# Interleaving the softmax-denominator matmuls with the score and weighted-context matmuls in the cross-attention loop

A Trainium2 kernel in raw Bass, reviewed for correctness before it was run.

## The reference

~~~python
import numpy as np
import jax
import jax.numpy as jnp
def _softmax(x, axis=-1):
    return jax.nn.softmax(x, axis=axis)
def _gelu(x):
    return jax.nn.gelu(x, approximate=True)
def _silu(x):
    return jax.nn.silu(x)
def _sigmoid(x):
    return jax.nn.sigmoid(x)
def _layernorm(x, axis=-1, eps=1e-05):
    m = jnp.mean(x, axis=axis, keepdims=True)
    v = jnp.var(x, axis=axis, keepdims=True)
    return (x - m) / jnp.sqrt(v + eps)
def _scatter_add(tgt, idx, src, axis=0):
    return tgt.at[idx].add(src)
def _segment_sum(src, seg, n):
    return jax.ops.segment_sum(src, seg, n)
kernel_name = 'mk_perceiver_d1_seqx_r4_888383'
def setup_inputs(seed: int=0):
    np.random.seed(seed)
    _w = jnp.asarray
    def _rec_inputs():
        import jax
        import jax.numpy as jnp
        _rk = jax.random.key(seed)
        x = -0.0003929 + 0.9999 * jax.random.normal(jax.random.fold_in(_rk, 1), (8, 64, 512), jnp.float32)
        _lenS = 64 - jax.random.randint(jax.random.fold_in(_rk, 7), (8,), 0, max(1, 64 // 4) + 1, jnp.int32)
        _lenS2 = 1601 - jax.random.randint(jax.random.fold_in(_rk, 8), (8,), 0, max(1, 1601 // 4) + 1, jnp.int32)
        _ctx_1024P = jax.random.normal(jax.random.fold_in(_rk, 11), (8, 16, 256), jnp.float32)
        _ctx_1024c = jax.random.dirichlet(jax.random.fold_in(_rk, 511), 0.3 * jnp.ones((16,), jnp.float32), (8, 1601))
        _ctx_1024t = jnp.einsum('bsk,bkd->bsd', _ctx_1024c, _ctx_1024P)
        _ctx_1024t = _ctx_1024t * jax.lax.rsqrt(jnp.mean(jnp.square(_ctx_1024t)) + 1e-12) * 0.953939
        ctx_1024 = 0.000227908 + 0.99994 * (_ctx_1024t + 0.3 * jax.random.normal(jax.random.fold_in(_rk, 611), (8, 1601, 256), jnp.float32))
        return (x, ctx_1024)
    x, ctx_1024 = _rec_inputs()
    def _L0_xattn_setup():
        import jax, jax.numpy as jnp
        import numpy as np
        EPS = 1e-05
        def rmsnorm(x, g, eps=EPS):
            var = jnp.mean(jnp.square(x), axis=-1, keepdims=True)
            return x * jax.lax.rsqrt(var + eps) * g
        key = jax.random.key(seed)
        ks = jax.random.split(key, 8)
        B, Sq, Skv = (2, 1024, 128)
        dim, cdim, H, D = (512, 256, 16, 128)
        inner = H * D
        s = lambda f: 1.0 / np.sqrt(f)
        return {'hidden_states': jax.random.normal(ks[0], (B, Sq, dim), jnp.float32), 'encoder_hidden_states': jax.random.normal(ks[1], (B, Skv, cdim), jnp.float32), 'Wq': jax.random.normal(ks[2], (dim, inner), jnp.float32) * s(dim), 'Wk': jax.random.normal(ks[3], (cdim, inner), jnp.float32) * s(cdim), 'Wv': jax.random.normal(ks[4], (cdim, inner), jnp.float32) * s(cdim), 'Wo': jax.random.normal(ks[5], (inner, dim), jnp.float32) * s(inner), 'gq': jnp.ones((D,), jnp.float32), 'gk': jnp.ones((D,), jnp.float32)}
    _L0_xattn_all = _L0_xattn_setup()
    _L0_xattn_in = {k: v for k, v in _L0_xattn_all.items() if k in ('Wq', 'Wk', 'Wv', 'Wo', 'gq', 'gk')}
    del _L0_xattn_all
    def _L0_attn_setup():
        import jax, jax.numpy as jnp
        import numpy as np
        B, T, C = (2, 512, 512)
        N_HEAD = 16
        key = jax.random.key(seed)
        k1, k2, k3 = jax.random.split(key, 3)
        scale = 1.0 / np.sqrt(C)
        return {'x': jax.random.normal(k1, (B, T, C), dtype=jnp.float32), 'w_attn': jax.random.normal(k2, (C, 3 * C), dtype=jnp.float32) * scale, 'b_attn': jnp.zeros((3 * C,), dtype=jnp.float32), 'w_proj': jax.random.normal(k3, (C, C), dtype=jnp.float32) * scale, 'b_proj': jnp.zeros((C,), dtype=jnp.float32)}
    _L0_attn_all = _L0_attn_setup()
    _L0_attn_in = {k: v for k, v in _L0_attn_all.items() if k in ('w_attn', 'b_attn', 'w_proj', 'b_proj')}
    del _L0_attn_all
    def _L0_ffn_setup():
        import jax, jax.numpy as jnp
        import numpy as np
        GROUP_SIZE = 64
        def ternary_quant(w_fp32, g=GROUP_SIZE):
            w = w_fp32.astype(jnp.bfloat16)
            w_g = w.reshape(-1, g)
            scale = jnp.clip(jnp.mean(jnp.abs(w_g), axis=-1, keepdims=True), 1e-08, None)
            q = jnp.clip(jnp.round(w_g / scale), -1, 1)
            w_hat = (q * scale).reshape(w.shape)
            return w + jax.lax.stop_gradient(w_hat - w)
        def rms_norm(x):
            eps = jnp.finfo(x.dtype).eps.astype(jnp.float32)
            xf = x.astype(jnp.float32)
            inv = jax.lax.rsqrt(jnp.mean(xf * xf, axis=-1, keepdims=True) + eps)
            return (xf * inv).astype(x.dtype)
        key = jax.random.key(seed)
        k1, k2, k3 = jax.random.split(key, 3)
        B, S, D = (2, 512, 512)
        H = 4 * D
        x = jax.random.normal(k1, (B, S, D), dtype=jnp.float32).astype(jnp.bfloat16)
        w_gate_up = jax.random.normal(k2, (2 * H, D), dtype=jnp.float32) * 0.02
        w_proj = jax.random.normal(k3, (D, H), dtype=jnp.float32) * 0.02
        return {'x': x, 'w_gate_up': w_gate_up, 'w_proj': w_proj}
    _L0_ffn_all = _L0_ffn_setup()
    _L0_ffn_in = {k: v for k, v in _L0_ffn_all.items() if k in ('w_gate_up', 'w_proj')}
    del _L0_ffn_all
    return {'x': x, 'ctx_1024': ctx_1024, 'L0_xattn_Wq': _L0_xattn_in['Wq'], 'L0_xattn_Wk': _L0_xattn_in['Wk'], 'L0_xattn_Wv': _L0_xattn_in['Wv'], 'L0_xattn_Wo': _L0_xattn_in['Wo'], 'L0_xattn_gq': _L0_xattn_in['gq'], 'L0_xattn_gk': _L0_xattn_in['gk'], 'L0_attn_w_attn': _L0_attn_in['w_attn'], 'L0_attn_b_attn': _L0_attn_in['b_attn'], 'L0_attn_w_proj': _L0_attn_in['w_proj'], 'L0_attn_b_proj': _L0_attn_in['b_proj'], 'L0_ffn_w_gate_up': _L0_ffn_in['w_gate_up'], 'L0_ffn_w_proj': _L0_ffn_in['w_proj']}
def reference(x, ctx_1024, L0_xattn_Wq, L0_xattn_Wk, L0_xattn_Wv, L0_xattn_Wo, L0_xattn_gq, L0_xattn_gk, L0_attn_w_attn, L0_attn_b_attn, L0_attn_w_proj, L0_attn_b_proj, L0_ffn_w_gate_up, L0_ffn_w_proj):
    import jax
    import jax.numpy as jnp
    def _L0_xattn_ref(hidden_states, encoder_hidden_states, Wq, Wk, Wv, Wo, gq, gk):
        import jax, jax.numpy as jnp
        import numpy as np
        EPS = 1e-05
        def rmsnorm(x, g, eps=EPS):
            var = jnp.mean(jnp.square(x), axis=-1, keepdims=True)
            return x * jax.lax.rsqrt(var + eps) * g
        B, Sq, _ = hidden_states.shape
        Skv = encoder_hidden_states.shape[1]
        D = gq.shape[0]
        H = Wq.shape[1] // D
        scale = 1.0 / np.sqrt(D)
        q = (hidden_states @ Wq).reshape(B, Sq, H, D)
        k = (encoder_hidden_states @ Wk).reshape(B, Skv, H, D)
        v = (encoder_hidden_states @ Wv).reshape(B, Skv, H, D)
        q = rmsnorm(q, gq)
        k = rmsnorm(k, gk)
        scores = jnp.einsum('bqhd,bkhd->bhqk', q, k) * scale
        attn = jax.nn.softmax(scores, axis=-1)
        out = jnp.einsum('bhqk,bkhd->bqhd', attn, v)
        out = out.reshape(B, Sq, H * D)
        return out @ Wo
    def _L0_attn_ref(x, w_attn, b_attn, w_proj, b_proj):
        import jax, jax.numpy as jnp
        import numpy as np
        B, T, C = (2, 512, 512)
        N_HEAD = 16
        Bb, Tt, Cc = x.shape
        hd = Cc // N_HEAD
        qkv = x @ w_attn + b_attn
        q, k, v = jnp.split(qkv, 3, axis=-1)
        def heads(t):
            return t.reshape(Bb, Tt, N_HEAD, hd).transpose(0, 2, 1, 3)
        q, k, v = (heads(q), heads(k), heads(v))
        att = jnp.einsum('bhqd,bhkd->bhqk', q, k) * hd ** (-0.5)
        causal = jnp.tril(jnp.ones((Tt, Tt), dtype=bool))
        att = jnp.where(causal[None, None], att, -jnp.inf)
        att = jax.nn.softmax(att, axis=-1)
        out = jnp.einsum('bhqk,bhkd->bhqd', att, v)
        out = out.transpose(0, 2, 1, 3).reshape(Bb, Tt, Cc)
        return out @ w_proj + b_proj
    def _L0_ffn_ref(x, w_gate_up, w_proj):
        import jax, jax.numpy as jnp
        import numpy as np
        GROUP_SIZE = 64
        def ternary_quant(w_fp32, g=GROUP_SIZE):
            w = w_fp32.astype(jnp.bfloat16)
            w_g = w.reshape(-1, g)
            scale = jnp.clip(jnp.mean(jnp.abs(w_g), axis=-1, keepdims=True), 1e-08, None)
            q = jnp.clip(jnp.round(w_g / scale), -1, 1)
            w_hat = (q * scale).reshape(w.shape)
            return w + jax.lax.stop_gradient(w_hat - w)
        def rms_norm(x):
            eps = jnp.finfo(x.dtype).eps.astype(jnp.float32)
            xf = x.astype(jnp.float32)
            inv = jax.lax.rsqrt(jnp.mean(xf * xf, axis=-1, keepdims=True) + eps)
            return (xf * inv).astype(x.dtype)
        wq_gu = ternary_quant(w_gate_up)
        gu = jnp.einsum('bsd,hd->bsh', x, wq_gu)
        gate, up = jnp.split(gu, 2, axis=-1)
        h = jax.nn.silu(gate) * up
        hn = rms_norm(h)
        wq_p = ternary_quant(w_proj)
        return jnp.einsum('bsh,dh->bsd', hn, wq_p)
    x = x + _L0_xattn_ref(_layernorm(x, axis=-1), ctx_1024, L0_xattn_Wq, L0_xattn_Wk, L0_xattn_Wv, L0_xattn_Wo, L0_xattn_gq, L0_xattn_gk)
    x = x + _L0_attn_ref(_layernorm(x, axis=-1), L0_attn_w_attn, L0_attn_b_attn, L0_attn_w_proj, L0_attn_b_proj)
    x = x + _L0_ffn_ref(_layernorm(x, axis=-1), L0_ffn_w_gate_up, L0_ffn_w_proj)
    return x
_drawn_inputs = setup_inputs
def setup_inputs(seed=0):
    import zlib
    import numpy as np
    out = dict(_drawn_inputs(seed))
    spreads = {'L0_xattn_gq': (1.0, 0.2),
     'L0_xattn_gk': (1.0, 0.2),
     'L0_attn_b_attn': (0.0, 0.1),
     'L0_attn_b_proj': (0.0, 0.1)}
    factors = {}
    for name, (base, spread) in spreads.items():
        noise = np.random.default_rng([zlib.crc32(name.encode()), seed]).standard_normal(out[name].shape)
        drawn = base * np.exp(spread * noise) if base else spread * noise
        out[name] = jnp.asarray(drawn.astype(out[name].dtype))
    for name, factor in factors.items():
        out[name] = (out[name] * factor).astype(out[name].dtype)
    return out
~~~

## The kernel before

This version passed the check below.

Parts that the change does not touch are left out, as marked.

~~~python
from contextlib import ExitStack
import concourse.bass as bass
import numpy as np
from concourse import mybir
F32 = mybir.dt.float32
F32R = mybir.dt.float32r
BF16 = mybir.dt.bfloat16
ALU = mybir.AluOpType
ACT = mybir.ActivationFunctionType
AX_X = mybir.AxisListType.X
P = 128
BANK = 512
KIB = 1024
class Region:
    def __init__(self, nc, start, end):
        self.nc, self.at, self.end = nc, start, end
    def take(self, name, shape, dt=F32):
        size = int(np.prod(shape[1:])) * mybir.dt.size(dt)
        size = -(-size // 32) * 32
        assert self.at + size <= self.end, (name, self.at, size, self.end)
        t = self.nc.alloc_sbuf_tensor_at(name, shape, dt, offset=self.at)
        self.at += size
        return t
class Engine:
# ... lines 25 to 44 left out
    def last(self):
        return (self.done, self.count, id(self.done)) if self.count else None
class Channel:
    def __init__(self, sem):
        self.sem, self.count = sem, 0
    def last(self):
        return (self.sem, self.count, id(self.sem)) if self.count else None
def perceiver_block(nc, x, ctx, ctxT, wq, wk, wkT, wv, wo, gq, gk, w_attn, b_qk, b_v, w_proj, b_proj,
                    wguT, wpT, out):
    B, TQ, DM = x.shape
    TK, CD = ctx.shape[1], ctx.shape[2]
    HD = gq.shape[0]
    H = wq.shape[1] // HD
    NT = B * TQ
    MT = NT // P
    KD = DM // P
    KC = CD // P
    HQ = H * TQ
    GH = BANK // HD
    NG = H // GH
    TT = -(-TK // P)
    SH = 16
    SD = DM // SH
    FF = wpT.shape[0]
    FT = FF // P
    NJ = FF // BANK
    NQK = 2 * DM // P
    GROUP = 64
    LN_EPS = 1e-5
    FFN_EPS = float(np.finfo(np.float32).eps)
    assert HD == P and HQ == 2 * BANK and TQ * B == BANK and DM == BANK
    with ExitStack() as whole:
        def sem(name):
            return whole.enter_context(nc.semaphore(name))
        PE, DVE, ACTE, POOL, SP = (Engine(sem(f"s_{n}")) for n in ("pe", "dve", "act", "pool", "sp"))
# ... lines 80 to 91 left out
        ps = whole.enter_context(nc.psum_tensor("ps", [P, 8 * BANK], F32))
# ... lines 93 to 95 left out
        qk_dram = nc.dram_tensor("qk_scratch", [B, P, KC * HQ], F32, kind="Internal").ap()
        pc_dram = nc.dram_tensor("pc_scratch", [B, P, KC * HQ], F32, kind="Internal").ap()
        tern_dram = nc.dram_tensor("ternary_scratch", [P, 3 * NJ, 4, BANK], BF16, kind="Internal").ap()
# ... lines 99 to 125 left out
        POOL.wait(m_ones)
        m_ones_col = POOL.do(lambda e: e.memset(ones_col[:], 1.0))
        m_ones_sq = POOL.do(lambda e: e.memset(ones_sq[:], 1.0))
        def passes3(dst, l_hi, l_lo, r_hi, r_lo, first, last):
# ... lines 130 to 190 left out
        k_rstd = keys.take("k_rstd", [P, 2, H])
        fq_raw = keys.take("fq_raw", [P, KC, HQ])
        work = Region(nc, keys_end, top)
        xT_hi = work.take("xT_hi", [P, KD, NT], F32R)
# ... lines 195 to 224 left out
        def split_wkT(g, c):
            half = slice(c * P, (c + 1) * P)
            wkT_split[g, c] = split(wkT_raw[:, g % 2, :, half], wkT_hi[:, :, half], wkT_lo[:, :, half],
                                    [wkT_in[g], fold_done.get((g - 1, c))])
        def wk_piece(i):
            return i // NG, slice(i % NG * BANK, (i % NG + 1) * BANK)
        def load_wk(i):
            k, cols = wk_piece(i)
            SP.wait(*(wk_split[i - 2] if i >= 2 else []))
            wk_in[i] = SP.dma(c_wk[i % 2], wk_raw[:, i % 2], wk_v[:, k, cols])
        def split_wk(i):
# ... lines 236 to 256 left out
        NQT = NG * MT
        Q_BANKS, T_BANKS, F_BANKS = (7, 0, 1), (2, 3), (4, 5, 6)
# ... lines 259 to 310 left out
        def fold(g, c):
# ... lines 312 to 314 left out
            for h in range(GH):
# ... lines 316 to 318 left out
                done = passes3(bank(fb), wkT_hi[:, h, c * P:(c + 1) * P], wkT_lo[:, h, c * P:(c + 1) * P],
                               qT_hi[:, g % 2, h], qT_lo[:, g % 2, h], True, True)
                eng = DVE if h == 0 else ACTE
                eng.wait(done, folded_out[c], first_kept[c])
                a = copy_on(eng, folded[:, c, :, h, :], bank(fb).rearrange("p (b q) -> p b q", b=B))
# ... lines 324 to 330 left out
            folded_out[c] = ACTE.dma(
                c_fold[c], qk_dram[1:B, :, c * HQ + cols.start:c * HQ + cols.stop].rearrange("b p n -> p b n"),
                folded[:, c, 1:B].rearrange("p b h q -> p b (h q)"))
            fold_done[g, c] = done
# ... lines 335 to 369 left out
        RING = 16
        LAG_P = TT + 2
        LAG_AV = TT + 3
        tiles = [(b, t, min(P, TK - t * P)) for b in range(B) for t in range(TT)]
        work = Region(nc, keys_end, top)
        fq_hi = work.take("fq_hi", [P, KC, HQ], F32R)
        fq_lo = work.take("fq_lo", [P, KC, HQ], F32R)
        w_raw = work.take("w_raw", [P, BANK])
        w_abs = work.take("w_abs", [P, BANK], BF16)
# ... lines 379 to 385 left out
        cn_lo = work.take("cn_lo", [P, 2, CD], F32R)
        ring = work.take("ring", [P, RING, HQ])
        p_hi = work.take("p_hi", [P, 2, HQ], F32R)
        p_lo = work.take("p_lo", [P, 2, HQ], F32R)
        run_max = work.take("run_max", [P, HQ])
        col_max = work.take("col_max", [P, 2, HQ])
        run_sum = work.take("run_sum", [P, HQ])
        recip = work.take("recip", [P, HQ])
        rec_col = lasting.take("rec_col", [P, HQ // P])
        pc_out = work.take("pc_out", [P, KC, HQ])
        c_fq, c_cT, c_cn = chans("fq", 1), chans("cT", 3), chans("cn", 3)
        c_pc = chans("pc", 1)
        c_w, c_tern = chans("w", 1), chans("tern", 1)
        S_BANK, AV_BANK = 2, 4
        RMAX = bass.bass_isa.ReduceOp.max
# ... lines 401 to 404 left out
        fq_in, fq_split, fq_used = {}, {}, {}
        k_free = [bank_free[0], bank_free[1]]
        sq_free2 = [[] for _ in range(NG)]
        s_scaled, s_done, r_ready, rstd_read = {}, {}, {}, {}
        maxed, max_ready, subbed, exped, summed, sum_read = {}, {}, {}, {}, {}, {}
        p_used, p_ready, slot_free = {}, {}, {}
        reciprocals_spread = []
        evacuated, pc_stored, diag_ready, scaled_out = {}, {}, {}, {}
        SUB_ON_POOL = ()
# ... lines 414 to 423 left out
            cT_split[s] = split(cT_raw[:, s % 3, :, 0:n], cT_hi[:, s % 2, :, 0:n], cT_lo[:, s % 2, :, 0:n],
                                [cT_in[s], cT_used.get(s - 2)])
        def split_cn(s):
            b, t, n = tiles[s]
            cn_split[s] = split(cn_raw[0:n, s % 3], cn_hi[0:n, s % 2], cn_lo[0:n, s % 2],
                                [cn_in[s], cn_used.get(s - 2)])
        def load_fq(b):
            SP.wait(*[m for ms in fq_split.get(b - 1, []) for m in ms])
            fq_in[b] = SP.dma(c_fq[0], fq_raw[:], qk_dram[b].rearrange("p (k n) -> p k n", k=KC))
        def split_fq(b):
            ready = [fq_in[b], fq_used[b - 1]] if b else first_kept
            fq_split[b] = [split(fq_raw[:, k], fq_hi[:, k], fq_lo[:, k], ready) for k in range(KC)]
        N = len(tiles)
        def ring_slot(s):
            return ring[0:tiles[s][2], s % RING]
        def key_bank(s, g):
            b, t, n = tiles[s]
            kb, cols, i = g % 2, slice(g * BANK, (g + 1) * BANK), s % 2
            PE.wait(*cT_split[s], *wk_ready, *k_free[kb])
            for k in range(KC):
                done = passes3(bank(kb)[0:n], cT_hi[:, i, k, 0:n], cT_lo[:, i, k, 0:n],
                               wk_hi[:, k, cols], wk_lo[:, k, cols], k == 0, k == KC - 1)
            return done
        def key_square(s, g, done):
            n, kb = tiles[s][2], g % 2
            ACTE.wait(done, *sq_free2[g])
            a = ACTE.do(lambda e: e.activation(sq[0:n, g], bank(kb)[0:n], ACT.Square))
            k_free[kb] = [a]
            return a
        def key_sum(s, g, a):
            n = tiles[s][2]
            DVE.wait(a, rstd_read.get(s - 2))
            a = DVE.do(lambda e: e.tensor_reduce(
                k_rstd[0:n, s % 2, g * GH:(g + 1) * GH], sq[0:n, g].rearrange("p (h d) -> p h d", h=GH),
                AX_X, ALU.add))
            sq_free2[g] = [a]
            return a
        def key_rstd(s, sums):
            n = tiles[s][2]
            rs = k_rstd[0:n, s % 2]
            DVE.wait(*sums)
            a = DVE.do(lambda e: e.tensor_scalar(rs, rs, 1.0 / HD, LN_EPS, ALU.mult, ALU.add))
            POOL.wait(a, m_half)
            r_ready[s] = POOL.do(lambda e: e.tensor_tensor(rs, rs, neg_half[0:n, 0:H], ALU.pow))
        def scores(s):
            b, t, n = tiles[s]
            i = s % 2
            PE.wait(*[m for ms in fq_split[b] for m in ms], s_scaled.get(s - 1))
            for half in range(2):
                hh = slice(half * BANK, (half + 1) * BANK)
                for k in range(KC):
                    done = passes3(bank(S_BANK + half)[0:n], cT_hi[:, i, k, 0:n], cT_lo[:, i, k, 0:n],
                                   fq_hi[:, k, hh], fq_lo[:, k, hh], k == 0, k == KC - 1)
            cT_used[s] = s_done[s] = done
            if t == TT - 1:
                fq_used[b] = done
        def scale_scores(s):
            n = tiles[s][2]
            DVE.wait(s_done[s], r_ready[s], *slot_free.get(s - RING, []))
            s_scaled[s] = rstd_read[s] = DVE.do(lambda e: e.tensor_tensor(
                ring_slot(s).rearrange("p (h q) -> p h q", h=H),
                bank(S_BANK, 2)[0:n].rearrange("p (h q) -> p h q", h=H),
                k_rstd[0:n, s % 2].unsqueeze(2).broadcast_to([n, H, TQ]), ALU.mult))
        def track_max(s):
            b, t, n = tiles[s]
            if t == 0:
                return
            if t == 1:
                DVE.wait(s_scaled[s], max_ready.get(b - 1))
                m = DVE.do(lambda e: e.tensor_tensor(run_max[:], ring_slot(s - 1), ring_slot(s), ALU.max))
                maxed[s - 1] = m
            else:
                DVE.wait(s_scaled[s], maxed[s - 1])
                m = DVE.do(lambda e: e.tensor_tensor(run_max[0:n], run_max[0:n], ring_slot(s), ALU.max))
            maxed[s] = m
        def tile_maxima(b):
            POOL.wait(maxed[b * TT + TT - 1], subbed.get(b * TT - TT + TT - 1))
            max_ready[b] = POOL.do(lambda e: e.partition_all_reduce(
                    col_max[:, b % 2], run_max[:], P, RMAX))
        def subtract_max(u):
            b, t, n = tiles[u]
            eng = POOL if t in SUB_ON_POOL else DVE
            eng.wait(max_ready[b], s_scaled[u], maxed[u])
            subbed[u] = eng.do(lambda e: e.tensor_tensor(
                ring_slot(u), ring_slot(u), col_max[0:n, b % 2], ALU.subtract))
        def exponential(u):
            ACTE.wait(subbed[u])
            exped[u] = ACTE.do(lambda e: e.activation(ring_slot(u), ring_slot(u), ACT.Exp))
        def numerator_hi(u):
            n = tiles[u][2]
            ACTE.wait(exped[u], p_used.get(u - 2))
            p_ready[u] = [ACTE.do(lambda e: e.copy(p_hi[0:n, u % 2], ring_slot(u)))]
        def numerator_lo(u):
            n = tiles[u][2]
            DVE.wait(exped[u], *p_ready[u], p_used.get(u - 2))
            p_ready[u].append(DVE.do(lambda e: e.tensor_tensor(
                p_lo[0:n, u % 2], ring_slot(u), p_hi[0:n, u % 2].bitcast(F32), ALU.subtract)))
            slot_free[u] = slot_free.get(u, []) + p_ready[u]
        def track_sum(u):
            b, t, n = tiles[u]
            if t == 0:
                return
            if t == 1:
                POOL.wait(exped[u], exped[u - 1], sum_read.get(b - 1))
                d = POOL.do(lambda e: e.tensor_tensor(run_sum[:], ring_slot(u - 1), ring_slot(u), ALU.add))
                slot_free[u - 1] = slot_free.get(u - 1, []) + [d]
            else:
                POOL.wait(exped[u], summed[u - 1])
                d = POOL.do(lambda e: e.tensor_tensor(run_sum[0:n], run_sum[0:n], ring_slot(u), ALU.add))
            slot_free[u] = slot_free.get(u, []) + [d]
            summed[u] = d
        def denominators(b):
            u = b * TT + TT - 1
            PE.wait(summed[u], m_ones_col, *k_free[0])
            for c in range(HQ // P):
                sum_read[b] = PE.do(lambda e, c=c: e.matmul(
                    bank(0)[:, c:c + 1], run_sum[:, c * P:(c + 1) * P], ones_col[:], start=True, stop=True))
            DVE.wait(sum_read[b])
            a = DVE.do(lambda e: e.reciprocal(rec_col[:], bank(0)[:, 0:HQ // P]))
            k_free[0] = [a]
            DVE.wait(a, m_ident, scaled_out.get(b - 1))
            diag_ready[b] = DVE.do(lambda e: e.tensor_tensor(
                recip[:].rearrange("p (c n) -> p c n", c=HQ // P),
                ident[:].unsqueeze(1).broadcast_to([P, HQ // P, P]),
                rec_col[:].unsqueeze(2).broadcast_to([P, HQ // P, P]), ALU.mult))
        def spread_reciprocals(b):
            copied = []
            for half in range(2):
                PE.wait(diag_ready[b], m_ones_sq, *k_free[half])
                a = PE.do(lambda e, half=half: e.matmul(
                    bank(half), ones_sq[:], recip[:, half * BANK:(half + 1) * BANK], start=True, stop=True))
                copied.append(a)
            for half in range(2):
                ACTE.wait(copied[1])
                a = ACTE.do(lambda e, half=half: e.copy(recip[:, half * BANK:(half + 1) * BANK], bank(half)))
                k_free[half] = [a]
                copied.append(a)
            return copied[2:]
        def normalise_context(b):
            DVE.wait(*spread_reciprocals(b), *evacuated[b])
            a = DVE.do(lambda e: e.tensor_tensor(
                pc_out[:], pc_out[:], recip[:].unsqueeze(1).broadcast_to([P, KC, HQ]), ALU.mult))
            scaled_out[b] = a
            SP.wait(a)
            pc_stored[b] = SP.dma(c_pc[0], pc_dram[b].rearrange("p (k n) -> p k n", k=KC), pc_out[:])
        def normalise_last():
            b, width = B - 1, GH * TQ
            DVE.wait(*reciprocals_spread, p_used[N - 1], pc_stored[b - 1], *keys_over)
            def scale(g):
                cols = slice(g * width, (g + 1) * width)
                dst = pc_raw[g][:, b] if g < 2 else pc_out[:, :, cols]
                pc_scaled.append(DVE.do(lambda e: e.tensor_tensor(
                    dst, bank(AV_BANK, 4).rearrange("p (c n) -> p c n", c=KC)[:, :, cols],
                    recip[:, cols].unsqueeze(1).broadcast_to([P, KC, width]), ALU.mult)))
                if g < 2:
                    pc_in[g].append(pc_scaled[-1])
            return scale
        def weighted_context(v, c2):
            b, t, n = tiles[v]
            PE.wait(*p_ready[v], *cn_split[v])
            if t == 0:
                PE.wait(*evacuated.get(b - 1, []))
            for half in range(2):
                cc = slice(c2 * P, (c2 + 1) * P)
                hh = slice(half * BANK, (half + 1) * BANK)
                dst = bank(AV_BANK + c2 * 2 + half)
                done = passes3(dst, cn_hi[0:n, v % 2, cc], cn_lo[0:n, v % 2, cc],
                               p_hi[0:n, v % 2, hh], p_lo[0:n, v % 2, hh], t == 0, t == TT - 1)
            if c2 == KC - 1:
                p_used[v] = cn_used[v] = done
        def evacuate(v):
            b = tiles[v][0]
            evacuated[b] = []
            for c2, eng in ((0, ACTE), (1, ACTE if b == B - 2 else DVE)):
                eng.wait(p_used[v], pc_stored.get(b - 1))
                src = bank(AV_BANK + 2 * c2, 2)
                evacuated[b].append(eng.do(
                    (lambda e, c2=c2, src=src: e.copy(pc_out[:, c2], src)) if eng is ACTE else
                    (lambda e, c2=c2, src=src: e.tensor_copy(pc_out[:, c2], src))))
        wgu_v = wguT.rearrange("(k p) n -> p k n", p=P)
        wp_v = wpT.rearrange("(k p) n -> p k n", p=P)
        pieces = []
        for j in range(NJ):
            for k in range(4):
                pieces.append((wgu_v[:, k, j * BANK:(j + 1) * BANK], tern_dram[:, 3 * j, k]))
            for k in range(4):
                pieces.append((wgu_v[:, k, FF + j * BANK:FF + (j + 1) * BANK], tern_dram[:, 3 * j + 1, k]))
            for k in range(4):
                pieces.append((wp_v[:, 4 * j + k, :], tern_dram[:, 3 * j + 2, k]))
        tern = {}
        def ternary_load(i):
            SP.wait(tern.get("abs"), tern.get("sgn"))
            tern["in"] = SP.dma(c_w[0], w_raw[:], pieces[i][0])
        def ternary_abs(i):
            ACTE.wait(tern["in"], tern.get("v"), tern.get("groups"), tern.get("out"))
            tern["abs"] = ACTE.do(lambda e: e.activation(w_abs[:], w_raw[:], ACT.Abs))
            tern["sgn"] = ACTE.do(lambda e: e.activation(w_sgn[:], w_raw[:], ACT.Sign))
        def ternary_groups(i):
            PE.wait(tern["abs"], m_ones, *k_free[0])
            tern["groups"] = PE.do(lambda e: e.matmul(bank(0), group_ones[:], w_abs[:], start=True, stop=True))
            ACTE.wait(tern["groups"], tern.get("v"))
            tern["mean"] = ACTE.do(lambda e: e.activation(w_scale[:], bank(0), ACT.Copy, scale=1.0 / GROUP))
            k_free[0] = [tern["mean"]]
        def ternary_round(i):
            DVE.wait(tern["mean"])
            m = DVE.do(lambda e: e.tensor_scalar(w_scale[:], w_scale[:], 1e-8, None, ALU.max))
            DVE.wait(m, tern.get("out"))
            m = DVE.do(lambda e: e.scalar_tensor_tensor(
                out=w_q[:], in0=w_scale[:], scalar=257.0 / 512.0, in1=w_abs[:], op0=ALU.mult, op1=ALU.is_lt))
            for other, op in ((w_scale, ALU.mult), (w_abs, ALU.subtract), (w_abs, ALU.add)):
                DVE.wait(m)
                m = DVE.do(lambda e, other=other, op=op: e.tensor_tensor(w_q[:], w_q[:], other[:], op))
            tern["v"] = m
            POOL.wait(m, tern["sgn"], tern.get("stored"))
            tern["out"] = POOL.do(lambda e: e.tensor_tensor(w_out[:], w_q[:], w_sgn[:], ALU.mult))
            SP.wait(tern["out"])
            tern["stored"] = SP.dma(c_tern[0], pieces[i][1], w_out[:])
        over = Region(nc, lasting_end, keys_end)
        wv_raw = over.take("wv_raw", [P, 2, KC, BANK])
        wo_raw = over.take("wo_raw", [P, 2, GH, DM])
        pc_raw0 = over.take("pc_raw0", [P, B, KC, GH * TQ])
        pc_raw1 = over.take("pc_raw1", [P, B, KC, GH * TQ])
        pc_raw = (pc_raw0, pc_raw1)
        c_g, c_wv, c_wo = chans("pcin", 4), chans("wv", 2), chans("wo", 2)
        NH3 = 3
        value_work = Region(nc, keys_end, top)
        wv_hi = value_work.take("wv_hi", [P, NH3, KC, HD], F32R)
        wv_lo = value_work.take("wv_lo", [P, NH3, KC, HD], F32R)
        wo_hi = value_work.take("wo_hi", [P, NH3, DM], F32R)
        wo_lo = value_work.take("wo_lo", [P, NH3, DM], F32R)
        assert value_work.at <= cn_raw_at
        wv_v = wv.rearrange("(k p) n -> p k n", p=P)
        wo_v = wo.rearrange("(h d) n -> d h n", d=P)
        v_used, wo_used, pc_split, wv_split, wo_split = {}, {}, {}, {}, {}
        wv_in, wo_in, pc_in = {}, {}, {}
        def load_v_weights(g):
            heads = range((g - 2) * GH, (g - 1) * GH) if g >= 2 else ()
            SP.wait(*[m for h in heads for m in wv_split[h] + wo_split[h]])
            wv_in[g] = SP.dma(c_wv[g % 2], wv_raw[:, g % 2], wv_v[:, :, g * BANK:(g + 1) * BANK])
            wo_in[g] = SP.dma(c_wo[g % 2], wo_raw[:, g % 2], wo_v[:, g * GH:(g + 1) * GH, :])
        def split_head_weights(head):
            g, h, i = head // GH, head % GH, head % NH3
            wv_split[head] = split(wv_raw[:, g % 2, :, h * HD:(h + 1) * HD], wv_hi[:, i], wv_lo[:, i],
                                   [wv_in[g], v_used.get(head - NH3)])
            wo_split[head] = split(wo_raw[:, g % 2, h], wo_hi[:, i], wo_lo[:, i],
                                   [wo_in[g], wo_used.get(head - NH3)])
        def group_cols(g, c2):
            return slice(c2 * HQ + g * GH * TQ, c2 * HQ + (g + 1) * GH * TQ)
        def load_pc(g, b0, b1, channels2):
            heads = range((g - 2) * GH, (g - 1) * GH) if g >= 2 else ()
            SP.wait(*[m for h in heads for m in pc_split[h]], pc_stored[b1 - 1])
            for c2 in range(KC):
                pc_in.setdefault(g, []).append(SP.dma(
                    channels2[c2], pc_raw[g % 2][:, b0:b1, c2, :],
                    pc_dram[b0:b1, :, group_cols(g, c2)].rearrange("b p n -> p b n")))
        def context_step(v):
            b, last_tile = tiles[v][0], tiles[v][1] == TT - 1
            if b > 0 and tiles[v][1] == (2 if b == B - 1 else 0):
                normalise_context(b - 1)
            if b == B - 1 and tiles[v][1] == TT - 3:
                for g in range(2):
                    load_pc(g, 0, B - 1, c_g[2 * g:2 * g + 2])
            if v == N - 1:
                denominators(b)
            weighted_context(v, 0)
            if v == N - 1:
                reciprocals_spread.extend(spread_reciprocals(b))
            weighted_context(v, 1)
            if last_tile and b < B - 2:
                denominators(b)
            if last_tile and b < B - 1:
                evacuate(v)
            if b == B - 1 and tiles[v][1] == 0:
                denominators(b - 1)
        load_cT(0)
        load_cT(1)
        load_cT(2)
        split_cT(0)
        piece_slots = [s for s, (b, t, n) in enumerate(tiles) if (
            t >= 2 if b == 0 else t in (3, 5, 7, 9, 11) if b == 1 else
            t in (1, 4, 6, 8, 10) or (b % 3 == 0 and t == TT - 2))][:len(pieces)]
        next_piece = 0
        for s in range(N + LAG_AV):
            u, v = s - LAG_P, s - LAG_AV
            key, num, av = s < N, 0 <= u < N, 0 <= v < N
            if key and s + 3 < N:
                load_cT(s + 3)
            piece = next_piece if s in piece_slots else None
            if av and v not in cn_split:
                numerator_lo(v)
                split_cn(v)
            if 1 <= s - 1 < N:
                scale_scores(s - 1)
            if 0 <= v + 3 < N:
                load_cn(v + 3)
            if av and not key:
                context_step(v)
            if num and u not in subbed:
                subtract_max(u)
            if 0 <= s - 1 < N and tiles[s - 1][1] == TT - 1:
                track_max(s - 1)
            sums = []
            sq_done = []
            for g in range(NG):
                if key:
                    sq_done.append(key_square(s, g, key_bank(s, g)))
                if g == NG - 1 and num and u not in exped:
                    exponential(u)
                if g == NG - 1 and s == N - 1:
                    subtract_max(u + 1)
                    exponential(u + 1)
                if g == 0 and s == 1:
                    split_fq(0)
                if g == 0 and s + 1 < N and s != 1:
                    split_cT(s + 1)
                if key:
                    sums.append(key_sum(s, g, sq_done[g]))
                if g == 1 and 1 <= s - 1 < N and tiles[s - 1][1] != TT - 1:
                    track_max(s - 1)
                if g == 2 and piece is not None:
                    ternary_abs(piece)
                    if piece + 1 < len(pieces):
                        ternary_load(piece + 1)
            if key:
                key_rstd(s, sums)
            if 0 <= s - 1 < N and tiles[s - 1][1] == TT - 1:
                tile_maxima(tiles[s - 1][0])
            if num:
                numerator_hi(u)
                track_sum(u)
            if piece is not None:
                ternary_groups(piece)
            if s == 0:
                for c in range(KC):
                    fold(NG - 1, c)
                stage1_marks = everything()
            if s == 1:
                for eng in (DVE, ACTE, POOL, SP):
                    eng.wait(*stage1_marks)
                PE.wait(*[m for ms in bank_free[2:] for m in ms])
                SP.wait(*folded_out)
                load_fq(1)
                ternary_load(0)
                scores(0)
                scale_scores(0)
                split_cT(2)
            ahead = not key and num and u + 1 < N
            if ahead and tiles[u][1] < TT - 1 and u + 1 not in subbed:
                subtract_max(u + 1)
            if num and not key:
                numerator_lo(u)
                split_cn(u)
            if s == N:
                keys_over = [s_done[N - 1], r_ready[N - 1], s_scaled[N - 1], maxed[N - 1], *sq_free2[NG - 1],
                             *[m for ms in fq_split[B - 1] for m in ms], cT_in[N - 1], tern["out"], tern["stored"]]
                SP.wait(*keys_over)
                load_v_weights(0)
                load_v_weights(1)
            if u == N - 1:
                for eng in (DVE, ACTE):
                    eng.wait(*keys_over)
                for head in range(NH3):
                    split_head_weights(head)
            if ahead and tiles[u][1] == TT - 1:
                subtract_max(u + 1)
            if key and s > 0:
                scores(s)
            if av and key:
                context_step(v)
            if key and s + 1 < N and tiles[s + 1][1] == 0:
                split_fq(tiles[s + 1][0])
                if tiles[s + 1][0] + 1 < B:
                    load_fq(tiles[s + 1][0] + 1)
            if piece is not None:
                ternary_round(piece)
                next_piece += 1
        assert next_piece == len(pieces)
        loop_over = everything()
        pc_scaled = []
        scale_last = normalise_last()
        pc_hi = value_work.take("pc_hi", [P, NH3, KC, B, TQ], F32R)
        pc_lo = value_work.take("pc_lo", [P, NH3, KC, B, TQ], F32R)
        oT_hi = value_work.take("oT_hi", [P, 2, NT], F32R)
        oT_lo = value_work.take("oT_lo", [P, 2, NT], F32R)
        attn_end = keys_end + 102 * KIB
        assert value_work.at <= attn_end
        attn_weights = Region(nc, attn_end, top)
        wa_hi = attn_weights.take("wa_hi", [P, 2, KD, BANK], F32R)
        wa_lo = attn_weights.take("wa_lo", [P, 2, KD, BANK], F32R)
        for eng in (DVE, ACTE, POOL):
            eng.wait(*loop_over)
        work = Region(nc, keys_end, attn_end)
        yT_hi = work.take("yT_hi", [P, KD, NT], F32R)
        yT_lo = work.take("yT_lo", [P, KD, NT], F32R)
        qkT_at = work.at
        qkT = work.take("qkT", [P, NQK, NT])
        v_nat = work.take("v_nat", [P, MT, DM])
        aT_hi = work.take("aT_hi", [P, KD, NT], F32R)
        aT_lo = work.take("aT_lo", [P, KD, NT], F32R)
        assert value_work.at <= work.at
        bias_v = work.take("bias_v", [P, DM])
        bias_o = work.take("bias_o", [P, DM])
        bias_qk = work.take("bias_qk", [P, NQK])
        mask = work.take("mask", [P, TQ])
        mask_b = work.take("mask_b", [P, TQ])
        sc = work.take("sc", [P, 2, SH, TQ])
        mx = work.take("mx", [P, 2, SH])
        rs4 = work.take("rs4", [P, 2, SH])
        p_diag = work.take("p_diag", [P, 2, SH, P])
        pT = work.take("pT", [P, 4, BANK])
        wa_raw3 = work.take("wa_raw3", [P, KD, BANK])
# ... lines 835 to 842 left out
        NEG = -1.0e30
# ... lines 844 to 859 left out
        V_BANKS, O_BANK = (0, 1), 4
        v_bank_free = [k_free[0], k_free[1]]
        v_done, o_split, o_scaled = {}, {}, {}
        def value_head(head):
# ... lines 864 to 874 left out
        def project_heads(heads):
            done = []
            for m in range(MT):
                cols = slice(m * P, (m + 1) * P)
                for head in heads:
                    i, j = head % 2, head % NH3
                    PE.wait(*o_split[head], *wo_split[head], *(av_out if head == 0 else []))
                    wo_used[head] = passes3(
                        bank(O_BANK + m), oT_hi[:, i, cols], oT_lo[:, i, cols], wo_hi[:, j], wo_lo[:, j],
# ... lines 884 to 962 left out
        PW = BANK // P
# ... lines 964 to 981 left out
        HPB = SH // 4
# ... lines 983 to 996 left out
        def causal_scores(m):
            for r in range(4):
                PE.wait(qk_ready[m], *bank_free[r])
            for j in range(HPB):
                for r in range(4):
                    rows = slice(r * SD, (r + 1) * SD)
                    for half in range(2):
                        tk = slice(m * P + half * TQ, m * P + (half + 1) * TQ)
                        dst = ps[half * TQ:(half + 1) * TQ, r * BANK + j * TQ:r * BANK + (j + 1) * TQ]
                        done = PE.do(lambda e, dst=dst, rows=rows, j=j, tk=tk: e.matmul(
                            dst, qkT[rows, j, tk], qkT[rows, NQK // 2 + j, tk], start=True, stop=True))
# ... lines 1008 to 1027 left out
        def causal_probs(m):
# ... lines 1029 to 1033 left out
            pd_done[m] = []
            for half, eng in ((0, DVE), (1, POOL)):
                hp = slice(half * TQ, (half + 1) * TQ)
                eng.wait(a, *diag_used[m - 2], POOL.last() if eng is POOL else None)
                pd_done[m].append(eng.do(lambda e, hp=hp: e.tensor_tensor(
                    p_diag[hp, i, :, hp], sc[hp, i], rs4[hp, i].unsqueeze(2).broadcast_to([TQ, SH, TQ]), ALU.mult)))
            sc_used[m] = pd_done[m]
        def attend(m):
            copied = {}
            diag_used[m] = []
            for step in range(5):
# ... lines 1045 to 1054 left out
                if step >= 1:
                    g = step - 1
                    PE.wait(copied[g], v_ready[m], *(bank_free[6] if g == 0 else []))
                    for h in range(4):
                        head = 4 * g + h
# ... lines 1060 to 1105 left out
        def widen(blk, on):
            marks = []
            for k in range(4):
                eng = on[k]
                eng.wait(w_bf_in, *([qk_read] if blk < 2 else []), POOL.last() if eng is POOL else None)
                if eng is POOL:
                    marks.append(POOL.do(lambda e, k=k: e.tensor_scalar(
                        wt[:, blk, k], w_bf[:, blk, k], 1.0, 0.0, ALU.mult, ALU.add)))
                else:
                    marks.append(copy_on(eng, wt[:, blk, k], w_bf[:, blk, k]))
            return marks
# ... lines 1117 to 1156 left out
        def down(f, marks):
            PE.wait(*marks, *wide[3 * (f // 4) + 2])
            for m in range(MT):
                cols = slice(m * P, (m + 1) * P)
                dst, w = bank(2 + m), wt[:, 3 * (f // 4) + 2, f % 4]
                PE.wait(*(bank_free[2 + m] if f == 0 else []))
                PE.quiet(lambda e, dst=dst, w=w, cols=cols: e.matmul(
                    dst, hT_hi[:, f % 2, cols], w, start=f == 0, stop=False))
# ... lines 1165 to 1171 left out
        def gate_or_up(f, up, m0, m1):
            bk, blk = (u_banks if up else g_banks)[f % 2], 3 * (f // 4) + up
            ws, toks = slice(f % 4 * P, (f % 4 + 1) * P), slice(m0 * P, m1 * P)
            PE.wait(*wide[blk], *bank_free[bk], *[x for m in range(m0, m1) for x in z_ready[m]])
# ... lines 1176 to 1188 left out
        for f in range(FT):
            j, fc = f // 4, f % 4
            gb = g_banks[f % 2]
            done = gate_or_up(f, 0, 2 if f == 0 else 0, MT)
            ACTE.wait(done, *h_free[f % 2])
            m_silu = ACTE.do(lambda e, f=f, gb=gb: e.activation(silu[:, f % 2], bank(gb), ACT.Silu))
            bank_free[gb] = [m_silu]
            done = gate_or_up(f, 1, 2 if f == 0 else 0, MT)
            ub = u_banks[f % 2]
            DVE.wait(m_silu, done, *h_free[f % 2])
# ... lines 1199 to 1204 left out
            if f == 0:
                sq_m = POOL.do(lambda e: e.tensor_scalar(sq_sum[:], h_sq[:, 0], 1.0, 0.0, ALU.mult, ALU.add))
            else:
                sq_m = POOL.do(lambda e, f=f: e.tensor_tensor(sq_sum[:], sq_sum[:], h_sq[:, f % 2], ALU.add))
            sq5_free[f % 2] = [sq_m]
# ... lines 1210 to 1217 left out
            pending = (f, mk)
        PE.wait(sq_m, m_ones_col, *bank_free[7])
        for m in range(MT):
            ssq = PE.do(lambda e, m=m: e.matmul(
# ... lines 1222 to 1240 left out
def kernel(**inputs):
# ... lines 1242 to 1265 left out
    for name, a in laid_out.items():
        a = np.ascontiguousarray(a)
        arrays[f"in_{name}"] = a
        args[name] = nc.dram_tensor(f"in_{name}", a.shape, mybir.dt.from_np(a.dtype), kind="ExternalInput").ap()
    out = nc.dram_tensor("out", arr["x"].shape, F32, kind="ExternalOutput").ap()
# ... lines 1271 to 1274 left out
~~~

## The change

Except for the last batch, the eight one-column matmuls that sum `run_sum` over partitions used to run back to back on the PE after a batch's last context tile. The change turns them into a list of small products. Except for the last batch, two are issued after each accumulation step of `scores`, or, for the second-to-last batch, two after each half of `weighted_context`, so that their fixed cost hides among long matmuls. The reciprocal and diagonal step becomes `reciprocals(b)`, issued once all eight products are out. `normalise_context` moves one tile later for the batches inside the key loop, so that the reciprocals are ready when it runs.

~~~diff
--- before.py
+++ after.py
@@ -464,17 +464,19 @@
             DVE.wait(*sums)
             a = DVE.do(lambda e: e.tensor_scalar(rs, rs, 1.0 / HD, LN_EPS, ALU.mult, ALU.add))
             POOL.wait(a, m_half)
             r_ready[s] = POOL.do(lambda e: e.tensor_tensor(rs, rs, neg_half[0:n, 0:H], ALU.pow))
-        def scores(s):
+        def scores(s, between=()):
             b, t, n = tiles[s]
             i = s % 2
             PE.wait(*[m for ms in fq_split[b] for m in ms], s_scaled.get(s - 1))
             for half in range(2):
                 hh = slice(half * BANK, (half + 1) * BANK)
                 for k in range(KC):
                     done = passes3(bank(S_BANK + half)[0:n], cT_hi[:, i, k, 0:n], cT_lo[:, i, k, 0:n],
                                    fq_hi[:, k, hh], fq_lo[:, k, hh], k == 0, k == KC - 1)
+                    for product in between[2 * (half * KC + k):2 * (half * KC + k) + 2]:
+                        product()
             cT_used[s] = s_done[s] = done
             if t == TT - 1:
                 fq_used[b] = done
         def scale_scores(s):
@@ -531,14 +533,15 @@
                 POOL.wait(exped[u], summed[u - 1])
                 d = POOL.do(lambda e: e.tensor_tensor(run_sum[0:n], run_sum[0:n], ring_slot(u), ALU.add))
             slot_free[u] = slot_free.get(u, []) + [d]
             summed[u] = d
-        def denominators(b):
-            u = b * TT + TT - 1
-            PE.wait(summed[u], m_ones_col, *k_free[0])
-            for c in range(HQ // P):
-                sum_read[b] = PE.do(lambda e, c=c: e.matmul(
+        def denominator_products(b):
+            def product(c):
+                PE.wait(summed[b * TT + TT - 1], m_ones_col, *k_free[0])
+                sum_read[b] = PE.do(lambda e: e.matmul(
                     bank(0)[:, c:c + 1], run_sum[:, c * P:(c + 1) * P], ones_col[:], start=True, stop=True))
+            return [lambda c=c: product(c) for c in range(HQ // P)]
+        def reciprocals(b):
             DVE.wait(sum_read[b])
             a = DVE.do(lambda e: e.reciprocal(rec_col[:], bank(0)[:, 0:HQ // P]))
             k_free[0] = [a]
             DVE.wait(a, m_ident, scaled_out.get(b - 1))
@@ -577,9 +580,9 @@
                     recip[:, cols].unsqueeze(1).broadcast_to([P, KC, width]), ALU.mult)))
                 if g < 2:
                     pc_in[g].append(pc_scaled[-1])
             return scale
-        def weighted_context(v, c2):
+        def weighted_context(v, c2, between=()):
             b, t, n = tiles[v]
             PE.wait(*p_ready[v], *cn_split[v])
             if t == 0:
                 PE.wait(*evacuated.get(b - 1, []))
@@ -588,8 +591,10 @@
                 hh = slice(half * BANK, (half + 1) * BANK)
                 dst = bank(AV_BANK + c2 * 2 + half)
                 done = passes3(dst, cn_hi[0:n, v % 2, cc], cn_lo[0:n, v % 2, cc],
                                p_hi[0:n, v % 2, hh], p_lo[0:n, v % 2, hh], t == 0, t == TT - 1)
+                for product in between[2 * half:2 * half + 2]:
+                    product()
             if c2 == KC - 1:
                 p_used[v] = cn_used[v] = done
         def evacuate(v):
             b = tiles[v][0]
@@ -677,25 +682,26 @@
                     channels2[c2], pc_raw[g % 2][:, b0:b1, c2, :],
                     pc_dram[b0:b1, :, group_cols(g, c2)].rearrange("b p n -> p b n")))
         def context_step(v):
             b, last_tile = tiles[v][0], tiles[v][1] == TT - 1
-            if b > 0 and tiles[v][1] == (2 if b == B - 1 else 0):
+            if b > 0 and tiles[v][1] == (2 if b == B - 1 else 1):
                 normalise_context(b - 1)
             if b == B - 1 and tiles[v][1] == TT - 3:
                 for g in range(2):
                     load_pc(g, 0, B - 1, c_g[2 * g:2 * g + 2])
+            small = denominator_products(b - 1) if b == B - 1 and tiles[v][1] == 0 else []
             if v == N - 1:
-                denominators(b)
-            weighted_context(v, 0)
+                for product in denominator_products(b):
+                    product()
+                reciprocals(b)
+            weighted_context(v, 0, small[0:4])
             if v == N - 1:
                 reciprocals_spread.extend(spread_reciprocals(b))
-            weighted_context(v, 1)
-            if last_tile and b < B - 2:
-                denominators(b)
+            weighted_context(v, 1, small[4:8])
+            if small:
+                reciprocals(b - 1)
             if last_tile and b < B - 1:
                 evacuate(v)
-            if b == B - 1 and tiles[v][1] == 0:
-                denominators(b - 1)
         load_cT(0)
         load_cT(1)
         load_cT(2)
         split_cT(0)
@@ -786,9 +792,13 @@
                     split_head_weights(head)
             if ahead and tiles[u][1] == TT - 1:
                 subtract_max(u + 1)
             if key and s > 0:
-                scores(s)
+                if 0 < v < N and tiles[v][1] == 0:
+                    scores(s, denominator_products(tiles[v][0] - 1))
+                    reciprocals(tiles[v][0] - 1)
+                else:
+                    scores(s)
             if av and key:
                 context_step(v)
             if key and s + 1 < N and tiles[s + 1][1] == 0:
                 split_fq(tiles[s + 1][0])
~~~

## The check

The check is the build for the chip, then a run in the instruction-level simulator with its race detector on. The run must end, and the outputs must be finite and agree with the reference within bounds. The ways it can end:

A. it passes
B. a data race: two accesses to the same memory (SBUF, PSUM or DRAM) that nothing orders, a PSUM bank conflict among them
C. a semaphore race: a wait that different increments can meet, or an increment or clear that is not ordered with a wait and can change what the wait sees
D. deadlock or hang: instructions wait on each other for ever, whether the build finds the cycle, the simulator stops, or the run times out
E. NaN or inf turns up in an output or on the way
F. wrong values: finite, but they differ from the reference by more than the check allows
G. a read of memory that was never written or still holds another tile's data, or an access out of bounds
H. the build refuses the kernel: no space, an operand or instruction that the hardware rules do not allow, or a check of the builder such as low-precision accumulation
I. the chip stops the program with an error

## The review, before the run

Sizes: B=8, TT=13, N=104, LAG_P=15, LAG_AV=16, so u = v + 1 in every trip.

**Coverage.** The key branch fires at v = 13, 26, …, 78 (s = 29 … 94) and covers batches 0 to 5. At v = 91 (s = 107, no key), `small` covers batch 6. At v = N-1 batch 7 is done. Each batch is handled once. `scores` has four (half, k) steps of two products, which makes eight. `small[0:4]` and `small[4:8]` with two halves each also make eight.

**run_sum: least trust.** POOL writes it in `track_sum`; PE reads it in the products. The reuse guard is at t == 1: `POOL.wait(exped[u], exped[u - 1], sum_read.get(b - 1))`. It only works if `sum_read[b-1]` has already been recorded when that line is traced.

- Before: `denominators(b)` ran in the trip where v was the batch's last tile and u was t=0 of the next batch. There `track_sum` returns at once. The overwrite came one trip later and found `sum_read`.
- After, s = 29: v = 13 is (b=1, t=0) and u = 14 is (b=1, t=1). The body reaches `track_sum(u)` under `if num:` before `scores(s, denominator_products(...))`.
- So `sum_read.get(0)` is None and the wait is dropped. POOL writes all of `run_sum[:]` with `ring_slot(13) + ring_slot(14)`.
- The products for batch 0, traced afterwards, wait only for `summed[12]`, `m_ones_col` and `k_free[0]`. None of these covers `summed[14]`.

Search for any other order. POOL's write waits on exponentials traced earlier, so no PE product can precede it by a chain. On the PE side, `scores(29)` waits for `fq_split` and `s_scaled[28]`, and `k_free[0]` is `key_square(29, 2)`. All of these come from work ahead of `track_sum(14)`. The first consumer of `summed[14]` is the ring slot reuse in `scale_scores(30)`, next trip. The POOL write and the PE read of `run_sum` are therefore unordered. If POOL wins, batch 0's denominators are made from batch 1's first two tiles. The same happens at s = 42, 55, 68, 81 and 94.

Batch 6 is safe. At s = 107 there is no key, so `context_step` runs early in the trip, before `track_sum(92)`. Batch 7 has no later writer of `run_sum`.

**Bank 0.** Each product waits `*k_free[0]`, the mark of bank 0's last reader. `reciprocals` sets `k_free[0] = [a]` before any later user. Safe.

**Accumulation groups.** The products use `start=True` in bank 0 only. The open groups are in banks 2 and 3, or 4 to 7. The eight columns are single matmuls and nothing accumulates, so clearing the bank's written bits does no harm, as the Trainium skill's PSUM page describes the zero region. Safe.

**rec_col and recip.** `DVE.wait(sum_read[b])` sees the eighth product, and PE completes matmuls in order. `recip` waits `scaled_out.get(b - 1)`. Safe.

**pc_out.** `normalise_context(b-1)` at t=1 follows `evacuated[b-1]`. The next `evacuate` at t=12 waits `pc_stored`. Safe.

**Build and Python.** `summed`, `diag_ready` and `evacuated` keys all exist when used. `c` is bound by `lambda c=c`. No new memory or shapes.

**Deadlock.** Every wait names a mark traced earlier, so there is no cycle. Semaphore counts still come from the same `do` path.

**Numerics.** Unchanged apart from the overwritten sum. Wrong denominators would be finite and positive, so F is what would remain if the detector missed the pair.

Chances: A 4%, B 88%, C 1%, D 1%, E 1%, F 4%, G 0%, H 1%, I 0%.

Forecast: B.

## The result

The version failed with a data race.

~~~text
RaceCondition: Single-core race (core 0)
WRITE(run_sum_97) without proper synchronization with prior op READ(run_sum_97) which is PE instruction #1613, but this WRITE is only synchronized with PE instructions through #1609.
Prior Instruction I-2010 :  PE Matmult wait:S[s_act]>=342 out=[dt.float32@ps_set:[[4096, 128], [1, 1]]] in=[dt.float32@ones_col_55_set:[[1, 128], [1, 1]], dt.float32@run_sum_97_set:[[1024, 128], [1, 128]]] start_tensor_calc=True stop_tensor_calc=True tile_size=(128, 128) tile_position=(0, 0)  update:S[s_pe]++1
Current Instruction I-15542 :  PL TensorTensor wait:S[s_act]>=344 out=[dt.float32@run_sum_97_set:[[1024, 128], [1, 1024]]] in=[dt.float32@ring_92_set+13312:[[16384, 128], [1, 1024]], dt.float32@ring_92_set+14336:[[16384, 128], [1, 1024]]] op=AluOpType.add  update:S[s_pool]++1
~~~

## The repair

A later version passed the same check. Against the failing version:

~~~diff
--- before.py
+++ after.py
@@ -677,19 +677,19 @@
         def load_pc(g, b0, b1, channels2):
             heads = range((g - 2) * GH, (g - 1) * GH) if g >= 2 else ()
             SP.wait(*[m for h in heads for m in pc_split[h]], pc_stored[b1 - 1])
             for c2 in range(KC):
                 pc_in.setdefault(g, []).append(SP.dma(
                     channels2[c2], pc_raw[g % 2][:, b0:b1, c2, :],
                     pc_dram[b0:b1, :, group_cols(g, c2)].rearrange("b p n -> p b n")))
         def context_step(v):
             b, last_tile = tiles[v][0], tiles[v][1] == TT - 1
-            if b > 0 and tiles[v][1] == (2 if b == B - 1 else 1):
+            if b > 0 and tiles[v][1] == (2 if b == B - 1 else 0):
                 normalise_context(b - 1)
             if b == B - 1 and tiles[v][1] == TT - 3:
                 for g in range(2):
                     load_pc(g, 0, B - 1, c_g[2 * g:2 * g + 2])
             small = denominator_products(b - 1) if b == B - 1 and tiles[v][1] == 0 else []
             if v == N - 1:
                 for product in denominator_products(b):
                     product()
                 reciprocals(b)
@@ -787,21 +787,21 @@
                 load_v_weights(1)
             if u == N - 1:
                 for eng in (DVE, ACTE):
                     eng.wait(*keys_over)
                 for head in range(NH3):
                     split_head_weights(head)
             if ahead and tiles[u][1] == TT - 1:
                 subtract_max(u + 1)
             if key and s > 0:
-                if 0 < v < N and tiles[v][1] == 0:
-                    scores(s, denominator_products(tiles[v][0] - 1))
-                    reciprocals(tiles[v][0] - 1)
+                if av and tiles[v][1] == TT - 1:
+                    scores(s, denominator_products(tiles[v][0]))
+                    reciprocals(tiles[v][0])
                 else:
                     scores(s)
             if av and key:
                 context_step(v)
             if key and s + 1 < N and tiles[s + 1][1] == 0:
                 split_fq(tiles[s + 1][0])
                 if tiles[s + 1][0] + 1 < B:
                     load_fq(tiles[s + 1][0] + 1)
             if piece is not None:
~~~

## Which parts matter

Each of these was run through the same check:

- only the part of the repair at lines 686 to 686 (from `if b > 0 and tiles[v][1] == (2 if b == B - 1 else 1):`) of the failing version: failed with a data race, as before
- only the part of the repair at lines 796 to 798 (from `if 0 < v < N and tiles[v][1] == 0:`) of the failing version: passed the check

## Why

The fault is a guard asked for before the thing it guards against has been recorded. `track_sum` protects `run_sum` at t == 1 with `POOL.wait(exped[u], exped[u - 1], sum_read.get(b - 1))`. The key `sum_read[b - 1]` exists only once a product from `denominator_products(b - 1)` has been traced. If it is missing, `.get` gives None and the wait vanishes without complaint.

With B = 8 and TT = 13, LAG_P is 15 and LAG_AV is 16, so u = v + 1. For batches 0 to 5 the old code called `denominators(b)` in the trip where v is the last tile of b. There u is t == 0 of the next batch, where `track_sum` returns at once, and the overwrite one trip later found its mark.

The new test `if 0 < v < N and tiles[v][1] == 0:` moves the products one trip later. The first such trip is s = 29, with v = 13 and u = 14 (batch 1, t == 1). In the loop body, `track_sum(u)` stands before `scores(s, denominator_products(tiles[v][0] - 1))`. POOL's overwrite of all of `run_sum` is therefore traced while `sum_read` has no entry for batch 0. The products traced after it wait for `summed[12]`, `m_ones_col` and `k_free[0]`, none of which follows the overwrite.

The message fits this trip:

- The write reads `ring` at 13312 and 14336, which are slots 13 and 14 of 1024 columns. Among the t == 1 tiles, only u = 14 falls on slot 14.
- The read writes column 0 of `ps` from the first 128 columns of `run_sum`, so it is the product c = 0.
- The write waits for `S[s_act]>=344`. Trip 29 has no ternary piece. If the value 342 that the read waits for is `key_square(29, 2)`, then 343 is `key_square(29, 3)` and 344 is `exponential(14)`.

Through that chain POOL knows of PE work only up to `key_bank(29, 3)`. That agrees with #1609 if `passes3` issues three counted matmuls before product #1613. The bodies of `passes3` and `Engine.wait` are left out, so this last count is a fit and not a proof.

The repair at lines 796 to 798 tests `if av and tiles[v][1] == TT - 1:` and issues the products for `tiles[v][0]`. They return to the trip where u is t == 0. `summed` of the last tile was traced one trip earlier, and the next trip's `track_sum` finds `sum_read[b]`. The guard before the overwrite now has a real mark to wait for, so this is a cure and not a silencing. Alone it passed the check.

The line that moves `normalise_context` from t == 1 back to t == 0 has nothing to do with the race. Alone it failed as before, and the check passes without it. The `between` lists, `reciprocals` and the `small` path stay in the passing version. Batch 6 was safe already, because at s = 107 the keyless branch runs `context_step` before `track_sum`.

By the same counting, trips 42, 55, 68, 81 and 94 carry the same gap. The run stopped at one report, so those are not shown. In this run the read came first, so no wrong value is shown either.

## On a chip

Yes, it could do harm: the Trainium skill's architecture page says that engines run in parallel and synchronise only through semaphores, and that unsynchronised access to the same memory is a real hazard. If GpSimd's add lands before the TensorE products read `run_sum`, a batch is divided by sums of the next batch's first two tiles, giving finite wrong values with no error. How often that order would occur on a chip is not shown; it rests on the skill page and the code, not on a run.

## The review in hindsight

The forecast and the cause were right. The deciding step was to compare trace order inside one trip: "The body reaches `track_sum(u)` under `if num:` before `scores(s, denominator_products(...))`", followed by "So `sum_read.get(0)` is None and the wait is dropped." The review then looked for an ordering by any other path before settling, and it separated out batch 6 correctly.

One detail is off. It says the first consumer of `summed[14]` through ring reuse is "in `scale_scores(30)`, next trip". At t == 1, `track_sum` also adds its mark to `slot_free[u - 1]`, so slot 13 carries it. Trip 30 calls `scale_scores(s - 1)`, which is `scale_scores(29)`, and that waits for `slot_free.get(13)`. This still comes after the products of trip 29, so the conclusion stands.

## What to carry to other kernels

When work is moved to a later point in a software-pipelined loop, check every `.get(...)` on the marks it records: a guard traced before its mark exists becomes no wait at all, and nothing complains at that line. Write out one trip with the real lags, and place the reader and the next writer of the buffer in code order. If the next writer is traced first, move the reader back ahead of it, as the repair did, so that the wait has something to name.
